# A change to a kernel

A Trainium2 kernel in raw Bass. Each change is traced through the code before it is run; then its result is given, and at the end why.

## The inputs

From the reference program:

~~~python
kernel_name = 'mk_adaln_ffn_d2_seqx_r8_7d9d22'
~~~

The reference program's inputs, by name, type and shape:

~~~text
x: float32 [64, 32, 512]
itok_B_0_7: int32 [64]
itok_B_2182_4065: int32 [64]
itok_B_6_15: int32 [64]
_lenS: int32 [64]
L0_cond_W_sess: float32 [8, 32, 64]
L0_cond_b_sess: float32 [8, 64]
L0_cond_W2: float32 [64, 32]
L0_cond_b2: float32 [32]
L0_ffn_qweight: int32 [64, 512]
L0_ffn_qzeros: int32 [4, 64]
L0_ffn_scales: float16 [4, 512]
L0_ffn_bias: float16 [512]
L1_cond_base_weight: float32 [512, 512]
L1_cond_base_bias: float32 [512]
L1_cond_lora_A_w: float32 [32, 16, 512]
L1_cond_lora_B_w: float32 [32, 512, 16]
L1_ffn_W: float32 [512, 512]
L1_ffn_b: float32 [512]
L1_ffn_A: float32 [512, 32]
L1_ffn_Bmat: float32 [32, 512]
L1_ffn_LiMEs: float32 [8, 32]
~~~

## The kernel

This version passes the check below. Parts that the changes do not touch are left out, as marked.

~~~python
from contextlib import ExitStack
import concourse.bass as bass
from concourse import mybir
F32 = mybir.dt.float32
F32R = mybir.dt.float32r
F16 = mybir.dt.float16
I32 = mybir.dt.int32
ALU = mybir.AluOpType
ACT = mybir.ActivationFunctionType
AX = mybir.AxisListType
P = 128
def adaln_ffn_program(nc, x, sess_ids, seq_lens, lora_ids, chan_counts, W_sess, b_sess, W2, b2,
                      qweight, qzeros, scales, bias16_in, Wb, bb, lora_A, lora_B, W, b, A, Bmat, LiMEs, out):
    NB, C, D = x.shape
    NT = NB * C // P
    BT = P // C
    NS, _, HID = W_sess.shape
    NA, RK, _ = lora_A.shape
    KC = D // P
    R32, NE = A.shape[1], LiMEs.shape[0]
    RH = BT * RK
    NZ = 2 * NE + R32
    ZW = 64
    AZW = RH + ZW
    NX = 2 * KC + 1
    EPS, WEPS = 1e-6, 1e-9
    DEPTH = 3
    x_rows = x.rearrange("b c t -> (b c) t")
    out_rows = out.rearrange("b c t -> (b c) t")
    L_hi_dram = nc.dram_tensor("L_hi_dram", [NA * RK, D], F32).ap()
    L_lo_dram = nc.dram_tensor("L_lo_dram", [NA * RK, D], F32).ap()
    L_z_dram = nc.dram_tensor("L_z_dram", [NA * RK, 2 * ZW], F32).ap()
    with ExitStack() as ctx:
        def sb(name, shape, dt):
            return ctx.enter_context(nc.sbuf_tensor(name, shape, dt))
        def sem(name):
            return ctx.enter_context(nc.semaphore(name))
        x_all = sb("x_all", [P, NT, D], F32)
        xT_all = sb("xT_all", [P, NT, NX, P], F32R)
        ATG = sb("ATG", [P, 2, KC, D], F32R)
        WT = sb("WT", [P, 2, KC, D], F32R)
        Wbs = sb("Wbs", [P, 2, KC, D], F32R)
        xT = sb("xT", [P, 2, NX, P], F32R)
        az = sb("az", [P, 2 * KC * 2 * AZW], F32R)
        gel = sb("gel", [P, 2, D], F32)
# ... lines 46 to 49 left out
        f16 = sb("f16", [P, D], F16)
        mask16 = sb("mask16", [P, D], F16)
        iota16 = sb("iota16", [P, D], F16)
        bias16 = sb("bias16", [P, D], F16)
        wsel = sb("wsel", [P, 2, HID], F32)
        wbd = sb("wbd", [P, 2, BT, HID], F32)
        lz = sb("lz", [P, 2, 2 * ZW], F32R)
        cz = sb("cz", [P, NZ], F32)
        zall = sb("zall", [P, NT, NZ], F32)
        Bstk = sb("Bstk", [P, D], F32R)
        Rz = sb("Rz", [P, 2, KC, ZW], F32R)
        ident = sb("ident", [P, P], F32)
        ident16 = sb("ident16", [P, P], F16)
        ids_i = sb("ids_i", [P, 4, NB], I32)
# ... lines 64 to 66 left out
        hmask = sb("hmask", [P, BT, RK], F32)
# ... lines 68 to 76 left out
        bsess = sb("bsess", [P, NT * 2], F32)
# ... lines 78 to 83 left out
        hmf = sb("hmf", [P, RH], F32)
        hs = sb("hs", [P, 2, P], F32)
# ... lines 86 to 101 left out
        azv = az[:, :].rearrange("p (b k s w) -> p b k s w", b=2, k=KC, s=2)
# ... lines 103 to 106 left out
        BD = gel[:, 0, :]
        zw = gel[:, 1, :].rearrange("p (t r) -> p t r", t=NT)
        rt = x1s[:, :, :].rearrange("p a (b n) -> p (a b) n", n=NT * NE)
        lrow = sb("lrow", [P, R32], F32)
        rowsel = sb("rowsel", [P, 2], F32)
        zlo = sb("zlo", [P, AZW], F32)
        zsum = sb("zsum", [P, RH], F32)
        bm_raw = x1s[:, 0, :]
        f32r_row = x1s[:, 1, :].bitcast(F32R)
        onehot, b_raw = hs[0:NS, 0, 0:NB], hs[0:NS, 1, 0:HID]
        li_raw = hmf[0:NE, 0:R32]
        qz_i = x1s[:, 1, 0:D // 8].bitcast(I32)
        fAT = x1s[0:R32, 1, :].rearrange("r (j p) -> r j p", j=KC)
        ps = [ctx.enter_context(nc.psum_tensor(f"ps{i}", [P, D], F32)) for i in range(7)]
        ps_ct = ctx.enter_context(nc.psum_tensor("ps_ct", [P, 2 * D], F16))
        ps_hid, ps_c, ps_f, ps_x, ps_z = ps[0:2], ps[2], ps[3], ps[4], ps[5]
        ps_s = ps[6]
        z_banks = ps_x, ps_z
        def main_bank(u):
            return ps[(u + 2) % 4]
        names_dma = ["ids", "w2", "bsess_in", "W", "fA", "li", "q", "qz", "sc", "bias", "lA", "lB", "Wb", "bb",
                     "crow_in", "bz_in", "Bm", "lrow", "x0", "x1", "x2", "x3"]
        dma = {n: sem("dma_" + n) for n in names_dma}
        s_L_st = [sem("L_stored0"), sem("L_stored1")]
        s_const, s_ids, s_deq, s_setup_ps, s_setup_hi, s_setup_lo = (sem(n) for n in (
            "const_ready", "ids_ready", "dequant_done", "setup_psum", "setup_hi", "setup_lo"))
        s_lB_hi, s_lB_lo, s_Wb_hi, s_Wb_lo = (sem(n) for n in ("lB_hi", "lB_lo", "Wb_hi", "Wb_lo"))
        s_sp, s_sv = sem("small_psum"), sem("small_evac")
        s_chain = sem("dve_chain")
        s_bbB = sem("bbB_ready")
        s_bst = sem("Bmat_split")
        s_pool = sem("pool_chain")
        s_masks, s_zlo, s_zsum = sem("masks_ready"), sem("z_lo_copied"), sem("h_summed")
# ... lines 140 to 142 left out
        s_lzd = [sem("lz_in0"), sem("lz_in1")]
        s_idxw, s_idxl, s_wbd, s_az = sem("idxw_ready"), sem("idxl_ready"), sem("wbd_ready"), sem("az_ready")
        s_hid, s_gelu, s_cond, s_mask, s_c16, s_ctp, s_cT, s_ffn, s_f16, s_b16, s_x1, s_xTp, s_hi, s_lo = (
            sem(n) for n in ("hid_psum", "gelu_done", "cond_psum", "tmask", "c16_ready", "ct_psum", "cT_ready",
                             "ffn_psum", "f16_ready", "f16_biased", "x1_ready", "x1T_psum", "x1T_hi", "x1T_lo"))
        s_hz, s_hm, s_hh, s_hs, s_hTp, s_hT, s_l48, s_zh = (
            sem(n) for n in ("hz_psum", "h_masked", "h_hi", "hs_ready", "hT_psum", "hT_ready", "z_psum", "z_ready"))
        s_x1st = [sem("x1_stored0"), sem("x1_stored1")]
        s_xTst = [sem("xT_stored0"), sem("xT_stored1")]
# ... lines 152 to 158 left out
        BSESS, LIT, D2, GZ, CZ, CROW = 1, 2, 3, 4, 5, 6
        R_MAX, R_SCALE, R_LOGITS, R_DIFF, R_W, R_WT = 1, 2, 3, 4, 5, 6
        class Step:
            def __init__(self, k, c):
                self.k, self.c = k, c
            def on(self, s):
                return not isinstance(self.k, int) or 0 <= self.c - s < NT
            def tile(self, s, plus=0):
                return 2 * self.k + (self.c - s + plus)
            def half(self, s, plus=0):
                return self.k + ((self.c - s) // 2 + plus)
            def par(self, s):
                return (self.c - s) % 2
            def past(self, s, back):
                return not isinstance(self.k, int) or self.c - s - back >= 0
        FIRST = DEPTH + 2
        LAST = NT - 1
        def run_phase_a(eng, body):
            for n in range(FIRST):
                body(Step(0, n))
            with eng.Fori(0, (LAST - FIRST) // 2) as k:
                body(Step(k, FIRST))
                body(Step(k, FIRST + 1))
            for n in range(LAST, NT + DEPTH):
                body(Step(0, n))
        def row(v):
            return v.rearrange("(a n) -> a n", a=1)
        @block.sync
        def _(sp):
            for i, ids in enumerate((sess_ids, seq_lens, lora_ids, chan_counts)):
                sp.dma_start(ids_i[:, i, :], row(ids).to_broadcast([P, NB])).then_inc(dma["ids"], 16)
            sp.dma_start(W_raw, W.rearrange("(m p) o -> p m o", p=P)).then_inc(dma["W"], 16)
            sp.dma_start(lA_raw, lora_A.rearrange("a r d -> (a r) d").rearrange("(m p) d -> p m d", p=P)).then_inc(dma["lA"], 16)
# ... lines 192 to 212 left out
            def stores(n):
                if n.on(2):
                    sp.wait_ge(s_x1, n.tile(2, 1))
                    sp.dma_start(x_all[:, n.tile(2), :], x1s[:, n.par(2), :]).then_inc(s_x1st[n.par(2)], 16)
                if n.on(3):
                    sp.wait_ge(s_hT, n.tile(3, 1))
                    sp.dma_start(xT_all[:, n.tile(3), :, :].bitcast(F32), xT[:, n.par(3), :, :].bitcast(F32)).then_inc(s_xTst[n.par(3)], 16)
            run_phase_a(sp, stores)
            with sp.Fori(0, NT) as t:
                sp.wait_ge(s_out_r, t + 1)
                sp.dma_start(out_rows[bass.ts(t, P), :], x_all[:, t, :]).then_inc(s_out, 16)
            sp.wait_ge(s_out, 16 * NT)
        @block.gpsimd
        def _(pool):
            count = [0]
            def link(ins):
                count[0] += 1
                ins.then_inc(s_pool, 1)
                pool.wait_ge(s_pool, count[0])
            def band(ap, pattern, width, mult=1, base=0):
                link(nc.gpsimd.affine_select(out=ap, in_=ap, compare_op=ALU.is_ge, fill=0.0, base=base,
                                             pattern=pattern, channel_multiplier=mult))
                link(nc.gpsimd.affine_select(out=ap, in_=ap, compare_op=ALU.is_ge, fill=0.0, base=width - 1 - base,
                                             pattern=[[-s, c] for s, c in pattern], channel_multiplier=-mult))
# ... lines 237 to 255 left out
            def pool_lo(dst, src, hi, got, done):
                pool.wait_ge(*got)
                nc.gpsimd.tensor_tensor(dst, src, hi.bitcast(F32), ALU.subtract).then_inc(done, 1)
            for j in range(KC):
                pool_lo(Wbs[:, 1, j, :], Wb_raw[:, j, :], Wbs[:, 0, j, :], (s_Wb_hi, j + 1), s_Wb_lo)
# ... lines 261 to 263 left out
            def gather_w(n, s):
                t, par = n.tile(s), n.par(s)
                if n.past(s, 2):
                    pool.wait_ge(s_wg[par], 16 * n.half(s))
                    pool.wait_ge(s_wbd, n.tile(s, -1))
                nc.gpsimd.tensor_copy(idxw[:, par:par + 1], idx_w[:, bass.ds(t, 1)]).then_inc(s_idxw, 1)
                pool.wait_ge(s_idxw, n.tile(s, 1))
                pool.sem_inc(s_gate, 1)
                nc.gpsimd.indirect_dma_start(
                    wsel[:, par, :], None, W_sess.rearrange("s c h -> (s c) h"),
                    bass.IndirectOffsetOnAxis(idxw[:, par:par + 1], 0)).then_inc(s_wg[par], 16)
            def make_wbd(n, s):
                t, par = n.tile(s), n.par(s)
                pool.wait_ge(s_wg[par], 16 * n.half(s, 1))
                if n.past(s, 2):
                    pool.wait_ge(s_hid, 2 * n.tile(s, -1))
                nc.gpsimd.tensor_tensor(
                    wbd[:, par, :, :], wsel[:, par, :].unsqueeze(1).to_broadcast([P, BT, HID]),
                    mch[:, t, :].unsqueeze(2).to_broadcast([P, BT, HID]), ALU.mult).then_inc(s_wbd, 1)
            def gather_a(n, s):
                t, par = n.tile(s), n.par(s)
                if n.past(s, 2):
                    pool.wait_ge(s_hz, n.tile(s, -1))
                for j in range(BT):
                    a = pool.value_load(ids_i[0:1, 2, bass.ds(4 * t + j, 1)], min_val=0, max_val=NA - 1)
                    last = nc.gpsimd.tensor_copy(
                        azv[:, par, :, :, RK * j:RK * j + RK],
                        ATG[:, :, :, bass.ds(a * RK, RK)].rearrange("p s k w -> p k s w"))
                    if j < BT - 1:
                        last.then_inc(s_pool, 1)
                last.then_inc(s_az, 1)
            def gather_lz(n, s):
                t, par = n.tile(s), n.par(s)
                if n.past(s, 2):
                    pool.wait_ge(s_lzd[par], 16 * n.half(s))
                    pool.wait_ge(s_l48, n.tile(s, -1))
                nc.gpsimd.tensor_copy(idxl[:, par:par + 1], idx_l[:, bass.ds(t, 1)]).then_inc(s_idxl, 1)
                pool.wait_ge(s_idxl, n.tile(s, 1))
                pool.sem_inc(s_gate, 1)
                nc.gpsimd.indirect_dma_start(
                    lz[:, par, :].bitcast(F32), None, L_z_dram,
                    bass.IndirectOffsetOnAxis(idxl[:, par:par + 1], 0)).then_inc(s_lzd[par], 16)
            pool.wait_ge(s_ids, 1)
            gather_w(Step(0, 0), 0)
            make_wbd(Step(0, 0), 0)
            def gathers(n):
                if n.on(-1):
                    gather_w(n, -1)
                if isinstance(n.k, int) and n.c == 2:
                    pool.wait_ge(s_setup_lo, 2 * KC)
                    pool.wait_ge(s_sv, GZ)
                    for m in range(2):
                        pool.wait_ge(s_L_st[m], 16 * 3 * 2)
                if n.on(2):
                    gather_lz(n, 2)
                    gather_a(n, 2)
                if n.on(-1):
                    make_wbd(n, -1)
            run_phase_a(pool, gathers)
            for par in range(2):
                pool.wait_ge(s_lzd[par], 16 * NT // 2)
            pool.wait_ge(s_hz, NT)
            def gather_L(t, u, reader=None):
                if reader is not None:
                    pool.wait_ge(s_main, reader)
                nc.gpsimd.tensor_copy(idxl[:, u:u + 1], idx_l[:, bass.ds(t, 1)]).then_inc(s_li, 1)
                pool.wait_ge(s_li, t + 1)
                pool.sem_inc(s_gate, 1)
                nc.gpsimd.indirect_dma_start(L_rows[u][:, 0, :].bitcast(F32), None, L_hi_dram,
                                             bass.IndirectOffsetOnAxis(idxl[:, u:u + 1], 0)).then_inc(s_lhd[u], 16)
                nc.gpsimd.indirect_dma_start(L_rows[u][0:RH, 1, :].bitcast(F32), None, L_lo_dram,
                                             bass.IndirectOffsetOnAxis(idxl[0:RH, u:u + 1], 0)).then_inc(s_lld[u], 16)
            gather_L(0, 0)
            gather_L(1, 1)
            pool.wait_ge(s_Gp, KC)
            nc.gpsimd.memset(zp[:, :, 3, 2:R32], 0.0).then_inc(s_zones, 1)
            nc.gpsimd.memset(zp[:, :, 3, 0:2], 1.0).then_inc(s_zones, 1)
            gather_L(2, 2)
            gather_L(3, 3)
# ... lines 343 to 346 left out
        def _(act):
            def copy(dst, src):
                return nc.scalar.activation(dst, src, ACT.Copy)
            act.dma_start(fA[:, :, :], A.rearrange("(p j) r -> p j r", j=KC)).then_inc(dma["fA"], 16)
# ... lines 351 to 363 left out
            act.dma_start(b2col[:, :],
                          b2.rearrange("(n a) -> n a", a=1).unsqueeze(0).to_broadcast([BT, C, 1])).then_inc(dma["w2"], 16)
            act.dma_start(bias16[:, :], row(bias16_in).to_broadcast([P, D])).then_inc(dma["bias"], 16)
            act.dma_start(bm_raw, Bmat.unsqueeze(0).to_broadcast([BT, R32, D])).then_inc(dma["Bm"], 16)
            act.dma_start(bz[:, :], row(b)[:, 0:NE].to_broadcast([P, NE])).then_inc(dma["bz_in"], 16)
            act.dma_start(lrow[:, :], LiMEs.unsqueeze(0).to_broadcast([P // NE, NE, R32])).then_inc(dma["lrow"], 16)
            def setup_hi(k, dst, src):
                act.wait_ge(s_setup_ps, k + 1)
                copy(dst, src).then_inc(s_setup_hi, 1)
            for j in range(KC):
                setup_hi(j, WT[:, 0, j, :], ps[j % 4][:, :])
            act.wait_ge(dma["lB"], 16)
            for j in range(KC):
                copy(lBs[:, 0, j, :].rearrange("p (a r) -> p a r", r=RK), lB_raw[:, :, j, :]).then_inc(s_lB_hi, 1)
            for j in range(KC):
                setup_hi(KC + j, ATG[:, 0, j, :], ps[j % 4][:, :])
            act.wait_ge(dma["Wb"], 16)
            for j in range(KC):
                copy(Wbs[:, 0, j, :], Wb_raw[:, j, :]).then_inc(s_Wb_hi, 1)
            for m in range(KC):
                if m >= 2:
                    act.wait_ge(s_L_st[m % 2], 48)
                act.wait_ge(s_setup_ps, 2 * KC + m + 1)
                copy(L_st[:, m % 2, 0:D], ps[m % 4][:, :]).then_inc(s_setup_hi, 1)
            def stages(n):
                if n.on(2):
                    act.wait_ge(s_ffn, n.tile(2, 1))
                    if n.past(2, 1):
                        act.wait_ge(s_x1, n.tile(2))
                    copy(f16[:, :], ps_f[:, :]).then_inc(s_f16, 1)
                if n.on(3):
                    act.wait_ge(s_hz, n.tile(3, 1))
                    if n.past(3, 1):
                        act.wait_ge(s_zh, n.tile(3))
                    copy(zlo[:, :], ps_z[:, AZW:2 * AZW]).then_inc(s_zlo, 1)
                    act.wait_ge(s_hTp, n.tile(3, 1))
                    copy(xT[:, n.par(3), NX - 1, :], ps_x[:, 0:P]).then_inc(s_hT, 1)
                for p in range(2):
                    if n.on(0):
                        act.wait_ge(s_hid, 2 * n.tile(0) + p + 1)
                        if isinstance(n.k, int) and n.c == 0 and p == 0:
                            act.wait_ge(s_bst, 1)
                            act.wait_ge(s_sv, BSESS)
                        if n.past(0, 1):
                            act.wait_ge(s_cond, n.tile(0))
                        nc.scalar.activation(gel[:, p, :], ps_hid[p][:, :], ACT.Gelu,
                                             bias=bsess[:, bass.ds(2 * n.tile(0) + p, 1)]).then_inc(s_gelu, 1)
                    if p == 0 and n.on(2):
                        act.wait_ge(s_xTp, n.tile(2, 1))
                        if isinstance(n.k, int) and n.c == 2:
                            for m in range(2):
                                act.wait_ge(s_L_st[m], 48 * KC // 2)
                        if n.past(2, 2):
                            act.wait_ge(s_xTst[n.par(2)], 16 * n.half(2))
                            act.wait_ge(s_l48, n.tile(2, -1))
                        copy(xT[:, n.par(2), 0:KC, :].rearrange("p k c -> p (k c)"), ps_x[:, :]).then_inc(s_hi, 1)
            run_phase_a(act, stages)
            act.wait_ge(s_rv, R_LOGITS)
            nc.scalar.activation(rt[:, 1, :], rt[:, 0, :], ACT.Exp).then_inc(s_ra, 1)
            for k in range(2):
                act.wait_ge(s_Gp, k + 1)
                if k == 0:
                    act.wait_ge(s_az, NT)
                copy(ATG[:, 0, k, :], ps[k % 2][:, :]).then_inc(s_Ghi, 1)
            act.wait_ge(s_rv, R_DIFF)
            nc.scalar.activation(rt[:, 3, :], rt[:, 4, :], ACT.Exp, scale=-2.0).then_inc(s_ra, 1)
            for k in range(2, KC):
                act.wait_ge(s_Gp, k + 1)
                copy(ATG[:, 0, k, :], ps[k % 2][:, :]).then_inc(s_Ghi, 1)
            for q in range(4):
                act.wait_ge(s_zTp, q + 1)
                copy(zT[:, 4 * q:4 * q + 4, :].rearrange("p t c -> p (t c)"), z_banks[q % 2][:, :]).then_inc(s_zTs, 1)
            act.wait_ge(s_zTs, 4)
            def fetch(t, u, reader=None):
                if reader is not None:
                    act.wait_ge(s_main, reader)
                copy(xT[:, u % 2, :, :], xT_all[:, bass.ds(t, 1), :, :].rearrange("p t k c -> p (t k) c").bitcast(F32)).then_inc(s_xc, 1)
                copy(zTu[:, u % 2, :], zT[:, t, :].bitcast(F32)).then_inc(s_zc, 1)
            fetch(4, 0)
            fetch(5, 1)
# ... lines 444 to 449 left out
        def _(dve):
            count = [0]
            def link(ins):
                count[0] += 1
                ins.then_inc(s_chain, 1)
                dve.wait_ge(s_chain, count[0])
            def tt(o, a, bb_, op):
                return nc.vector.tensor_tensor(o, a, bb_, op)
            def ts_(o, a, s1, s2, op0, op1=None):
                return nc.vector.tensor_scalar(o, a, s1, s2, op0, op1) if op1 is not None else \
                    nc.vector.tensor_scalar(o, a, s1, None, op0)
            def stt(o, a, s, c, op0, op1):
                return nc.vector.scalar_tensor_tensor(out=o, in0=a, scalar=s, in1=c, op0=op0, op1=op1)
            def lo_of(dst, src, hi):
                return tt(dst, src, hi.bitcast(F32), ALU.subtract)
            dve.wait_ge(s_masks, 1)
            nc.vector.tensor_copy(ident16[:, :], ident[:, :]).then_inc(s_const, 1)
            link(ts_(pid_i[:, 1:2], pid_i[:, 0:1], C - 1, None, ALU.bitwise_and))
            link(ts_(pid_i[:, 2:3], pid_i[:, 0:1], RK - 1, None, ALU.bitwise_and))
# ... lines 469 to 487 left out
            def setup_lo(k, dst, src, hi, eng_sem=s_setup_lo):
                dve.wait_ge(s_setup_hi, k + 1)
                lo_of(dst, src, hi).then_inc(eng_sem, 1)
# ... lines 491 to 504 left out
            link(nc.vector.tensor_copy(liT[:, :], ps_z[0:R32, 0:NE]))
            nc.vector.tensor_copy(fAT[:, :, :].rearrange("r j p -> r (j p)"), ps_s[0:R32, :]).then_inc(s_sv, 1)
            for s in range(2):
                nc.vector.tensor_copy(Rz[:, s, :, 0:NE], WT[:, s, :, 0:NE].bitcast(F32))
# ... lines 509 to 513 left out
            link(nc.vector.tensor_copy(Rz[:, 0, :, NE:2 * NE], d2))
            lo_of(Rz[:, 1, :, NE:2 * NE], d2, Rz[:, 0, :, NE:2 * NE]).then_inc(s_sv, 1)
            dve.wait_ge(dma["bb"], 16)
            bbw = bb_raw[:, :].unsqueeze(2).to_broadcast([P, KC, P])
            link(nc.vector.tensor_copy(bbB[:, 0, :, :], bbw))
            tt(bbB[:, 1, :, :], bbw, bbB[:, 0, :, :].bitcast(F32), ALU.subtract).then_inc(s_bbB, 1)
            dve.wait_ge(s_sp, GZ)
            gz = ps_s[:, 0:KC * ZW].rearrange("p (k w) -> p k w", w=ZW)
            for par in range(2):
# ... lines 523 to 526 left out
                else:
                    g.then_inc(s_sv, 1)
            dve.wait_ge(s_sv, GZ)
            dve.wait_ge(s_lzp, 1)
            for m in range(KC):
# ... lines 532 to 536 left out
                lo_of(L_st[:, m % 2, 2 * D + ZW:2 * D + 2 * ZW], lzp,
                      L_st[:, m % 2, 2 * D:2 * D + ZW]).then_inc(s_setup_lo, 1)
                if m == 0:
                    dve.wait_ge(dma["sc"], 32)
# ... lines 541 to 553 left out
            link(nc.vector.tensor_copy(cz[:, :], ps_s[:, 0:NZ]))
            tt(cz[:, 0:NE], cz[:, 0:NE], bz[:, :], ALU.add).then_inc(s_sv, 1)
            dve.wait_ge(s_sp, CROW)
            dve.wait_ge(dma["crow_in"], 16)
            tt(crow, crow, ps_f[:, :], ALU.add).then_inc(s_sv, 1)
            dve.wait_ge(s_sv, CROW)
            last = slice(3 * R32, P)
            link(nc.vector.tensor_copy(f32r_row[last, :], crow[last, :]))
            link(lo_of(crow[last, :], crow[last, :], f32r_row[last, :]))
            link(ts_(crow[last, :], crow[last, :], rowsel[last, 1:2], None, ALU.mult))
            stt(Bstk[last, :], f32r_row[last, :].bitcast(F32), rowsel[last, 0:1], crow[last, :],
                ALU.mult, ALU.add).then_inc(s_bst, 1)
            dve.wait_ge(dma["w2"], 16 * 3)
            dve.wait_ge(dma["bias"], 16)
            def stages(n):
                if n.on(3):
                    t = n.tile(3)
                    dve.wait_ge(s_zlo, n.tile(3, 1))
                    tt(zsum[:, :], ps_z[:, 0:RH], zlo[:, 0:RH], ALU.add).then_inc(s_zsum, 1)
                    dve.wait_ge(s_zsum, n.tile(3, 1))
                    tt(hmf[:, :], zsum[:, :], hmask[:, :, :].rearrange("p j r -> p (j r)"), ALU.mult).then_inc(s_hm, 1)
                    dve.wait_ge(s_hm, n.tile(3, 1))
                    if n.past(3, 1):
                        dve.wait_ge(s_hTp, t)
                    nc.vector.tensor_copy(hs[:, 0, 0:RH].bitcast(F32R), hmf[:, :]).then_inc(s_hh, 1)
                    dve.wait_ge(s_hh, n.tile(3, 1))
                    tt(hs[:, 0, RH:2 * RH], hmf[:, :], hs[:, 0, 0:RH], ALU.subtract).then_inc(s_hs, 1)
                if n.on(2):
                    t, par = n.tile(2), n.par(2)
                    dve.wait_ge(s_f16, n.tile(2, 1))
                    tt(f16[:, :], f16[:, :], bias16[:, :], ALU.add).then_inc(s_b16, 1)
                    dve.wait_ge(s_b16, n.tile(2, 1))
                    if n.past(2, 2):
                        dve.wait_ge(s_x1st[par], 16 * n.half(2))
                        dve.wait_ge(s_xTp, n.tile(2, -1))
                    tt(x1s[:, par, :], x_all[:, t, :], f16[:, :], ALU.add).then_inc(s_x1, 1)
                if n.on(1):
                    t = n.tile(1)
                    dve.wait_ge(s_mask, n.tile(1, 1))
                    dve.wait_ge(s_cond, n.tile(1, 1))
                    if n.past(1, 1):
                        dve.wait_ge(s_ctp, t)
                    stt(c16[:, :].rearrange("p (e w) -> p w e", e=8), ps_c[:, :].rearrange("p (w e) -> p w e", e=8),
                        b2col[:, :], mask16[:, :].rearrange("p (w e) -> p w e", e=8), ALU.add, ALU.mult).then_inc(s_c16, 1)
                    dve.wait_ge(s_ctp, n.tile(1, 1))
                    if n.past(1, 1):
                        dve.wait_ge(s_ffn, t)
                    nc.vector.tensor_copy(cT16[:, :], ps_ct[:, 0:D]).then_inc(s_cT, 1)
                if n.on(0):
                    if n.past(0, 1):
                        dve.wait_ge(s_c16, n.tile(0))
                    ts_(mask16[:, :], iota16[:, :], sel[:, 1, bass.ds(n.tile(0), 1)], None, ALU.is_lt).then_inc(s_mask, 1)
                if n.on(2):
                    par = n.par(2)
                    dve.wait_ge(s_hi, n.tile(2, 1))
                    lo_of(xT[:, par, KC:2 * KC, :].rearrange("p k c -> p (k c)"), ps_x[:, :],
                          xT[:, par, 0:KC, :].rearrange("p k c -> p (k c)")).then_inc(s_lo, 1)
                if n.on(3):
                    dve.wait_ge(s_l48, n.tile(3, 1))
                    tt(zall[:, n.tile(3), :], ps_z[:, RH:RH + NZ], zlo[:, RH:RH + NZ], ALU.add).then_inc(s_zh, 1)
            run_phase_a(dve, stages)
            dve.wait_ge(s_zh, NT)
            link(tt(zall[:, :, :], zall[:, :, :], cz[:, :].unsqueeze(1).to_broadcast([P, NT, NZ]), ALU.add))
            for par in range(2):
                dve.wait_ge(s_x1st[par], 16 * NT // 2)
            steps = [0]
            def signal(ins):
                steps[0] += 1
                ins.then_inc(s_rv, 1)
                dve.wait_ge(s_rv, steps[0])
            ne3 = [P, NT, NE]
            def v(i):
                return rt[:, i, :].rearrange("p (t e) -> p t e", e=NE)
            def col(i):
                return rt[:, 7, i * NT:(i + 1) * NT]
            def bc(ap):
                return ap.unsqueeze(2).to_broadcast(ne3)
# ... lines 631 to 658 left out
            for k in range(2):
                dve.wait_ge(s_Ghi, k + 1)
                lo_of(ATG[:, 1, k, :], ps[k % 2][:, :], ATG[:, 0, k, :]).then_inc(s_Glo, 1)
            dve.wait_ge(dma["lrow"], 16)
            link(tt(BD.rearrange("p (t r) -> p t r", t=NT), blk[:, :, 0:1].to_broadcast([P, NT, R32]),
# ... lines 664 to 672 left out
            for k in range(2, KC):
                dve.wait_ge(s_Ghi, k + 1)
                lo_of(ATG[:, 1, k, :], ps[k % 2][:, :], ATG[:, 0, k, :]).then_inc(s_Glo, 1)
            dve.wait_ge(s_rp, 3)
            signal(nc.vector.tensor_copy(rt[:, 5, :].rearrange("p (n a) -> p n a", a=2),
# ... lines 678 to 687 left out
            def finish(t, u):
                dve.wait_ge(s_main, t + 1)
                tt(x_all[:, t, :], x_all[:, t, :], main_bank(u)[:, :], ALU.add).then_inc(s_out_r, 1)
# ... lines 691 to 694 left out
        def _(pe):
            mm = nc.tensor.matmul
            def split_product(dst, lhs, rhs, start=True, stop=True):
                n = 0
                for j in range(KC):
                    for a, c in ((0, 0), (0, 1), (1, 0)):
                        last = mm(dst, lhs(a, j), rhs(c, j), start=start and n == 0, stop=stop and n == 3 * KC - 1)
                        n += 1
                return last
# ... lines 704 to 723 left out
            pe.wait_ge(dma["fA"], 16)
            pe.wait_ge(s_sv, BSESS)
            nc.tensor.transpose(ps_z[0:R32, 0:NE], li_raw[:, :], ident[0:NE, 0:NE])
            for j in range(KC):
                last = nc.tensor.transpose(ps_s[0:R32, j * P:(j + 1) * P], fA[:, j, :], ident[:, :])
            last.then_inc(s_sp, 1)
            pe.wait_ge(s_sv, LIT)
            for j in range(KC):
                last = mm(ps_s[:, j * NE:(j + 1) * NE], fAT[:, j, :], liT[:, :], start=j == 0, stop=j == KC - 1,
                          skip_group_check=True)
            last.then_inc(s_sp, 1)
            pe.wait_ge(s_sv, D2)
            pe.wait_ge(s_Wb_lo, KC)
            for k in range(KC):
# ... lines 738 to 745 left out
            for m in range(KC):
                pe.wait_ge(s_setup_lo, KC + m + 1)
                rows = slice(m * P, (m + 1) * P)
                last = split_product(ps[m % 4][:, :], lambda a, j: lBs[:, a, j, rows], lambda a, j: WT[:, a, j, :])
                last.then_inc(s_setup_ps, 1)
            pe.wait_ge(s_bbB, 1)
            pe.wait_ge(s_sv, GZ)
            last = split_product(ps_s[:, 0:ZW], lambda a, j: bbB[:, a, j, :], lambda a, j: Rz[:, a, j, :])
            last.then_inc(s_sp, 1)
            pe.wait_ge(s_setup_lo, 3 * KC)
            last = split_product(ps_f[:, :], lambda a, j: bbB[:, a, j, :], lambda a, j: WT[:, a, j, :])
            last.then_inc(s_sp, 1)
            pe.wait_ge(s_sv, CROW)
            pe.wait_ge(dma["w2"], 16 * 3)
            pe.wait_ge(dma["x0"], 16)
            pe.wait_ge(s_deq, 1)
            def hidden(n, p):
                t = n.tile(0)
                if p == 0:
                    pe.wait_ge(s_wbd, n.tile(0, 1))
                if n.past(0, 1):
                    pe.wait_ge(s_gelu, 2 * t + (p - 1))
                mm(ps_hid[p][:, :], wbd[:, n.par(0), 2 * p:2 * p + 2, :].rearrange("p a h -> p (a h)"),
                   x_all[:, t, :], start=True, stop=True).then_inc(s_hid, 1)
            def stages(n):
                if isinstance(n.k, int) and n.c == 3:
                    for g in ("x1", "x2", "x3"):
                        pe.wait_ge(dma[g], 16)
                if n.on(3):
                    t, par = n.tile(3), n.par(3)
                    pe.wait_ge(s_lo, n.tile(3, 1))
                    pe.wait_ge(s_az, n.tile(3, 1))
                    if n.past(3, 1):
                        pe.wait_ge(s_zh, t)
                    for k in range(KC):
                        if k == KC - 1:
                            for kk in range(KC):
                                mm(ps_z[:, 0:AZW], xT[:, par, KC + kk, :], azv[:, par, kk, 0, :],
                                   start=False, stop=False, skip_group_check=True)
                        last = mm(ps_z[:, 0:2 * AZW], xT[:, par, k, :], azv[:, par, k, :, :].rearrange("p s w -> p (s w)"),
                                  start=k == 0, stop=k == KC - 1, skip_group_check=True)
                    last.then_inc(s_hz, 1)
                if n.on(1):
                    t = n.tile(1)
                    pe.wait_ge(s_gelu, 2 * t + 2)
                    if n.past(1, 1):
                        pe.wait_ge(s_c16, t)
                    for p in range(2):
                        last = mm(ps_c[2 * C * p:2 * C * p + 2 * C, :], W2bd[:, :, :].rearrange("p a s -> p (a s)"),
                                  gel[:, p, :], start=True, stop=True)
                    last.then_inc(s_cond, 1)
                if n.on(3):
                    pe.wait_ge(s_hs, n.tile(3, 1))
                    nc.tensor.transpose(ps_x[:, 0:P], hs[:, 0, :], ident[:, :]).then_inc(s_hTp, 1)
                if n.on(0):
                    hidden(n, 0)
                if n.on(2):
                    t, par = n.tile(2), n.par(2)
                    pe.wait_ge(s_x1, n.tile(2, 1))
                    if n.past(2, 1):
                        pe.wait_ge(s_hT, t)
                    for k in range(KC):
                        last = nc.tensor.transpose(ps_x[:, k * P:(k + 1) * P], x1s[:, par, k * P:(k + 1) * P], ident[:, :])
                    last.then_inc(s_xTp, 1)
                if n.on(1):
                    t = n.tile(1)
                    pe.wait_ge(s_c16, n.tile(1, 1))
                    if n.past(1, 1):
                        pe.wait_ge(s_cT, t)
                    for c in range(KC):
                        last = nc.tensor.transpose(ps_ct[:, c * P:(c + 1) * P], c16[:, c * P:(c + 1) * P], ident16[:, :])
                    last.then_inc(s_ctp, 1)
                if n.on(0):
                    hidden(n, 1)
                if n.on(3):
                    par = n.par(3)
                    pe.wait_ge(s_hT, n.tile(3, 1))
                    pe.wait_ge(s_lzd[par], 16 * n.half(3, 1))
                    for c in range(2):
                        last = mm(ps_z[:, RH:AZW], xT[:, par, NX - 1, :], lz[:, par, c * ZW:(c + 1) * ZW],
                                  start=False, stop=c == 1, skip_group_check=True)
                    last.then_inc(s_l48, 1)
                if n.on(1):
                    t = n.tile(1)
                    pe.wait_ge(s_cT, n.tile(1, 1))
                    if n.past(1, 1):
                        pe.wait_ge(s_f16, t)
                    for c in range(KC):
                        last = mm(ps_f[:, :], cT16[:, c * P:(c + 1) * P], W16[:, c, :], start=c == 0, stop=c == KC - 1)
                    last.then_inc(s_ffn, 1)
            run_phase_a(pe, stages)
            def G_rows(k):
                if k >= 2:
                    pe.wait_ge(s_Glo, k - 1)
                split_product(ps[k % 2][:, :], lambda a, j: Wbs[:, a, j, k * P:(k + 1) * P],
                              lambda a, j: WT[:, a, j, :]).then_inc(s_Gp, 1)
            def main_x(u, operands, with_G=False):
                q = 0
                for j in range(KC):
                    if with_G:
                        pe.wait_ge(s_Glo, j + 1)
                    for a, c in ((0, 0), (0, 1), (1, 0)):
                        mm(main_bank(u)[:, :], operands[:, a * KC + j, :], ATG[:, c, j, :], start=q == 0, stop=False)
                        q += 1
            def main_rest(k, u, operands, zt):
                dst = main_bank(u)[:, :]
                pe.wait_ge(s_lhd[u], 16 * k + 16)
                mm(dst, operands[:, NX - 1, :], L_rows[u][:, 0, :], start=False, stop=False)
                pe.wait_ge(s_lld[u], 16 * k + 16)
                mm(dst, operands[0:RH, NX - 1, :], L_rows[u][0:RH, 1, :], start=False, stop=False)
                mm(dst, zt, Bstk[:, :], start=False, stop=True).then_inc(s_main, 1)
            G_rows(0)
            pe.wait_ge(s_rv, R_MAX)
            mm(ps_s[0:2, 0:P], small[:, 0:2], ident[:, :], start=True, stop=True).then_inc(s_rp, 1)
            pe.wait_ge(s_rv, R_SCALE)
            mm(ps_s[:, 0:2], ones2[:, :], small[0:2, 6:8], start=True, stop=True).then_inc(s_rp, 1)
            for k in range(1, KC):
                G_rows(k)
            for par in range(2):
                pe.wait_ge(s_xTst[par], 16 * NT // 2)
            main_x(0, xT_all[:, 0], with_G=True)
            pe.wait_ge(s_rv, R_W)
            nc.tensor.transpose(ps_s[:, 0:P], rt[:, 2, :], ident[:, :]).then_inc(s_rp, 1)
            main_x(1, xT_all[:, 1])
            pe.wait_ge(s_rv, R_WT)
            mm(ps_z[:, :], rt[:, 5, :], BD, start=True, stop=True).then_inc(s_rp, 1)
            main_x(2, xT_all[:, 2])
            main_x(3, xT_all[:, 3])
            pe.wait_ge(s_zones, 2)
            for q in range(4):
# ... lines 876 to 881 left out
                last.then_inc(s_zTp, 1)
            pe.wait_ge(s_bst, 1)
            for u in range(4):
                if u == 0:
# ... lines 886 to 894 left out
INPUTS = ['x', 'itok_B_0_7', 'itok_B_2182_4065', 'itok_B_6_15', '_lenS',
# ... lines 896 to 899 left out
def kernel(**inputs):
# ... lines 901 to 905 left out
    for name in INPUTS:
        a = np.ascontiguousarray(inputs[name])
        arrays["in_" + name] = a
        args.append(nc.dram_tensor("in_" + name, a.shape, mybir.dt.from_np(a.dtype), kind="ExternalInput").ap())
    args.append(nc.dram_tensor("out_0", inputs["x"].shape, mybir.dt.float32, kind="ExternalOutput").ap())
# ... lines 911 to 913 left out
~~~

## The check

Each version is built for the chip and then run in the instruction-level simulator with its race detector on. The run must end, and the outputs must be finite and agree with the reference within bounds. A version can fail by a data race, a semaphore race, a deadlock, NaN or inf, wrong values, a read of memory that it has not written, or a refusal by the build. The simulator fills memory that was never written with NaN and refuses most reads of bytes that still belong to an earlier tile.

## Change 1, to the kernel above

~~~diff
--- before.py
+++ after.py
@@ -121,6 +121,7 @@
         ps_ct = ctx.enter_context(nc.psum_tensor("ps_ct", [P, 2 * D], F16))
         ps_hid, ps_c, ps_f, ps_x, ps_z = ps[0:2], ps[2], ps[3], ps[4], ps[5]
         ps_s = ps[6]
+        z_half = ps_z[:, 0:2 * AZW], ps_z[:, 2 * AZW:4 * AZW]
         z_banks = ps_x, ps_z
         def main_bank(u):
             return ps[(u + 2) % 4]
@@ -280,18 +281,6 @@
                 nc.gpsimd.tensor_tensor(
                     wbd[:, par, :, :], wsel[:, par, :].unsqueeze(1).to_broadcast([P, BT, HID]),
                     mch[:, t, :].unsqueeze(2).to_broadcast([P, BT, HID]), ALU.mult).then_inc(s_wbd, 1)
-            def gather_a(n, s):
-                t, par = n.tile(s), n.par(s)
-                if n.past(s, 2):
-                    pool.wait_ge(s_hz, n.tile(s, -1))
-                for j in range(BT):
-                    a = pool.value_load(ids_i[0:1, 2, bass.ds(4 * t + j, 1)], min_val=0, max_val=NA - 1)
-                    last = nc.gpsimd.tensor_copy(
-                        azv[:, par, :, :, RK * j:RK * j + RK],
-                        ATG[:, :, :, bass.ds(a * RK, RK)].rearrange("p s k w -> p k s w"))
-                    if j < BT - 1:
-                        last.then_inc(s_pool, 1)
-                last.then_inc(s_az, 1)
             def gather_lz(n, s):
                 t, par = n.tile(s), n.par(s)
                 if n.past(s, 2):
@@ -310,13 +299,10 @@
                 if n.on(-1):
                     gather_w(n, -1)
                 if isinstance(n.k, int) and n.c == 2:
-                    pool.wait_ge(s_setup_lo, 2 * KC)
-                    pool.wait_ge(s_sv, GZ)
                     for m in range(2):
                         pool.wait_ge(s_L_st[m], 16 * 3 * 2)
                 if n.on(2):
                     gather_lz(n, 2)
-                    gather_a(n, 2)
                 if n.on(-1):
                     make_wbd(n, -1)
             run_phase_a(pool, gathers)
@@ -385,6 +371,15 @@
                     act.wait_ge(s_L_st[m % 2], 48)
                 act.wait_ge(s_setup_ps, 2 * KC + m + 1)
                 copy(L_st[:, m % 2, 0:D], ps[m % 4][:, :]).then_inc(s_setup_hi, 1)
+            def gelu(n, p):
+                act.wait_ge(s_hid, 2 * n.tile(0) + p + 1)
+                if isinstance(n.k, int) and n.c == 0 and p == 0:
+                    act.wait_ge(s_bst, 1)
+                    act.wait_ge(s_sv, BSESS)
+                if n.past(0, 1):
+                    act.wait_ge(s_cond, n.tile(0))
+                nc.scalar.activation(gel[:, p, :], ps_hid[p][:, :], ACT.Gelu,
+                                     bias=bsess[:, bass.ds(2 * n.tile(0) + p, 1)]).then_inc(s_gelu, 1)
             def stages(n):
                 if n.on(2):
                     act.wait_ge(s_ffn, n.tile(2, 1))
@@ -395,28 +390,35 @@
                     act.wait_ge(s_hz, n.tile(3, 1))
                     if n.past(3, 1):
                         act.wait_ge(s_zh, n.tile(3))
-                    copy(zlo[:, :], ps_z[:, AZW:2 * AZW]).then_inc(s_zlo, 1)
+                    copy(zlo[:, :], z_half[n.par(3)][:, AZW:2 * AZW]).then_inc(s_zlo, 1)
+                if n.on(0):
+                    gelu(n, 0)
+                if n.on(2):
+                    act.wait_ge(s_xTp, n.tile(2, 1))
+                    if isinstance(n.k, int) and n.c == 2:
+                        for m in range(2):
+                            act.wait_ge(s_L_st[m], 48 * KC // 2)
+                    if n.past(2, 2):
+                        act.wait_ge(s_xTst[n.par(2)], 16 * n.half(2))
+                        act.wait_ge(s_l48, n.tile(2, -1))
+                    copy(xT[:, n.par(2), 0:KC, :].rearrange("p k c -> p (k c)"), ps_x[:, :]).then_inc(s_hi, 1)
+                if n.on(2):
+                    t, par = n.tile(2), n.par(2)
+                    if isinstance(n.k, int) and n.c == 2:
+                        act.wait_ge(s_setup_lo, 2 * KC)
+                        act.wait_ge(s_sv, GZ)
+                    if n.past(2, 2):
+                        act.wait_ge(s_hz, n.tile(2, -1))
+                    for j in range(BT):
+                        a = act.value_load(ids_i[0:1, 2, bass.ds(4 * t + j, 1)], min_val=0, max_val=NA - 1)
+                        last = copy(azv[:, par, :, :, RK * j:RK * j + RK],
+                                    ATG[:, :, :, bass.ds(a * RK, RK)].rearrange("p s k w -> p k s w").bitcast(F32))
+                    last.then_inc(s_az, 1)
+                if n.on(0):
+                    gelu(n, 1)
+                if n.on(3):
                     act.wait_ge(s_hTp, n.tile(3, 1))
-                    copy(xT[:, n.par(3), NX - 1, :], ps_x[:, 0:P]).then_inc(s_hT, 1)
-                for p in range(2):
-                    if n.on(0):
-                        act.wait_ge(s_hid, 2 * n.tile(0) + p + 1)
-                        if isinstance(n.k, int) and n.c == 0 and p == 0:
-                            act.wait_ge(s_bst, 1)
-                            act.wait_ge(s_sv, BSESS)
-                        if n.past(0, 1):
-                            act.wait_ge(s_cond, n.tile(0))
-                        nc.scalar.activation(gel[:, p, :], ps_hid[p][:, :], ACT.Gelu,
-                                             bias=bsess[:, bass.ds(2 * n.tile(0) + p, 1)]).then_inc(s_gelu, 1)
-                    if p == 0 and n.on(2):
-                        act.wait_ge(s_xTp, n.tile(2, 1))
-                        if isinstance(n.k, int) and n.c == 2:
-                            for m in range(2):
-                                act.wait_ge(s_L_st[m], 48 * KC // 2)
-                        if n.past(2, 2):
-                            act.wait_ge(s_xTst[n.par(2)], 16 * n.half(2))
-                            act.wait_ge(s_l48, n.tile(2, -1))
-                        copy(xT[:, n.par(2), 0:KC, :].rearrange("p k c -> p (k c)"), ps_x[:, :]).then_inc(s_hi, 1)
+                    copy(xT[:, n.par(3), NX - 1, :], ps_s[:, 0:P]).then_inc(s_hT, 1)
             run_phase_a(act, stages)
             act.wait_ge(s_rv, R_LOGITS)
             nc.scalar.activation(rt[:, 1, :], rt[:, 0, :], ACT.Exp).then_inc(s_ra, 1)
@@ -566,27 +568,22 @@
             dve.wait_ge(dma["w2"], 16 * 3)
             dve.wait_ge(dma["bias"], 16)
             def stages(n):
+                if n.on(2):
+                    dve.wait_ge(s_f16, n.tile(2, 1))
+                    tt(f16[:, :], f16[:, :], bias16[:, :], ALU.add).then_inc(s_b16, 1)
                 if n.on(3):
-                    t = n.tile(3)
                     dve.wait_ge(s_zlo, n.tile(3, 1))
-                    tt(zsum[:, :], ps_z[:, 0:RH], zlo[:, 0:RH], ALU.add).then_inc(s_zsum, 1)
-                    dve.wait_ge(s_zsum, n.tile(3, 1))
-                    tt(hmf[:, :], zsum[:, :], hmask[:, :, :].rearrange("p j r -> p (j r)"), ALU.mult).then_inc(s_hm, 1)
-                    dve.wait_ge(s_hm, n.tile(3, 1))
-                    if n.past(3, 1):
-                        dve.wait_ge(s_hTp, t)
-                    nc.vector.tensor_copy(hs[:, 0, 0:RH].bitcast(F32R), hmf[:, :]).then_inc(s_hh, 1)
-                    dve.wait_ge(s_hh, n.tile(3, 1))
-                    tt(hs[:, 0, RH:2 * RH], hmf[:, :], hs[:, 0, 0:RH], ALU.subtract).then_inc(s_hs, 1)
+                    tt(zsum[:, :], z_half[n.par(3)][:, 0:RH], zlo[:, 0:RH], ALU.add).then_inc(s_zsum, 1)
                 if n.on(2):
                     t, par = n.tile(2), n.par(2)
-                    dve.wait_ge(s_f16, n.tile(2, 1))
-                    tt(f16[:, :], f16[:, :], bias16[:, :], ALU.add).then_inc(s_b16, 1)
                     dve.wait_ge(s_b16, n.tile(2, 1))
                     if n.past(2, 2):
                         dve.wait_ge(s_x1st[par], 16 * n.half(2))
                         dve.wait_ge(s_xTp, n.tile(2, -1))
                     tt(x1s[:, par, :], x_all[:, t, :], f16[:, :], ALU.add).then_inc(s_x1, 1)
+                if n.on(3):
+                    dve.wait_ge(s_zsum, n.tile(3, 1))
+                    tt(hmf[:, :], zsum[:, :], hmask[:, :, :].rearrange("p j r -> p (j r)"), ALU.mult).then_inc(s_hm, 1)
                 if n.on(1):
                     t = n.tile(1)
                     dve.wait_ge(s_mask, n.tile(1, 1))
@@ -595,6 +592,15 @@
                         dve.wait_ge(s_ctp, t)
                     stt(c16[:, :].rearrange("p (e w) -> p w e", e=8), ps_c[:, :].rearrange("p (w e) -> p w e", e=8),
                         b2col[:, :], mask16[:, :].rearrange("p (w e) -> p w e", e=8), ALU.add, ALU.mult).then_inc(s_c16, 1)
+                if n.on(3):
+                    dve.wait_ge(s_hm, n.tile(3, 1))
+                    if n.past(3, 1):
+                        dve.wait_ge(s_hTp, n.tile(3))
+                    nc.vector.tensor_copy(hs[:, 0, 0:RH].bitcast(F32R), hmf[:, :]).then_inc(s_hh, 1)
+                    dve.wait_ge(s_hh, n.tile(3, 1))
+                    tt(hs[:, 0, RH:2 * RH], hmf[:, :], hs[:, 0, 0:RH], ALU.subtract).then_inc(s_hs, 1)
+                if n.on(1):
+                    t = n.tile(1)
                     dve.wait_ge(s_ctp, n.tile(1, 1))
                     if n.past(1, 1):
                         dve.wait_ge(s_ffn, t)
@@ -610,7 +616,7 @@
                           xT[:, par, 0:KC, :].rearrange("p k c -> p (k c)")).then_inc(s_lo, 1)
                 if n.on(3):
                     dve.wait_ge(s_l48, n.tile(3, 1))
-                    tt(zall[:, n.tile(3), :], ps_z[:, RH:RH + NZ], zlo[:, RH:RH + NZ], ALU.add).then_inc(s_zh, 1)
+                    tt(zall[:, n.tile(3), :], z_half[n.par(3)][:, RH:RH + NZ], zlo[:, RH:RH + NZ], ALU.add).then_inc(s_zh, 1)
             run_phase_a(dve, stages)
             dve.wait_ge(s_zh, NT)
             link(tt(zall[:, :, :], zall[:, :, :], cz[:, :].unsqueeze(1).to_broadcast([P, NT, NZ]), ALU.add))
@@ -775,14 +781,14 @@
                     t, par = n.tile(3), n.par(3)
                     pe.wait_ge(s_lo, n.tile(3, 1))
                     pe.wait_ge(s_az, n.tile(3, 1))
-                    if n.past(3, 1):
-                        pe.wait_ge(s_zh, t)
+                    if n.past(3, 2):
+                        pe.wait_ge(s_zh, n.tile(3, -1))
                     for k in range(KC):
                         if k == KC - 1:
                             for kk in range(KC):
-                                mm(ps_z[:, 0:AZW], xT[:, par, KC + kk, :], azv[:, par, kk, 0, :],
+                                mm(z_half[par][:, 0:AZW], xT[:, par, KC + kk, :], azv[:, par, kk, 0, :],
                                    start=False, stop=False, skip_group_check=True)
-                        last = mm(ps_z[:, 0:2 * AZW], xT[:, par, k, :], azv[:, par, k, :, :].rearrange("p s w -> p (s w)"),
+                        last = mm(z_half[par], xT[:, par, k, :], azv[:, par, k, :, :].rearrange("p s w -> p (s w)"),
                                   start=k == 0, stop=k == KC - 1, skip_group_check=True)
                     last.then_inc(s_hz, 1)
                 if n.on(1):
@@ -794,16 +800,13 @@
                         last = mm(ps_c[2 * C * p:2 * C * p + 2 * C, :], W2bd[:, :, :].rearrange("p a s -> p (a s)"),
                                   gel[:, p, :], start=True, stop=True)
                     last.then_inc(s_cond, 1)
-                if n.on(3):
-                    pe.wait_ge(s_hs, n.tile(3, 1))
-                    nc.tensor.transpose(ps_x[:, 0:P], hs[:, 0, :], ident[:, :]).then_inc(s_hTp, 1)
                 if n.on(0):
                     hidden(n, 0)
                 if n.on(2):
                     t, par = n.tile(2), n.par(2)
                     pe.wait_ge(s_x1, n.tile(2, 1))
                     if n.past(2, 1):
-                        pe.wait_ge(s_hT, t)
+                        pe.wait_ge(s_lo, t)
                     for k in range(KC):
                         last = nc.tensor.transpose(ps_x[:, k * P:(k + 1) * P], x1s[:, par, k * P:(k + 1) * P], ident[:, :])
                     last.then_inc(s_xTp, 1)
@@ -818,13 +821,10 @@
                 if n.on(0):
                     hidden(n, 1)
                 if n.on(3):
-                    par = n.par(3)
-                    pe.wait_ge(s_hT, n.tile(3, 1))
-                    pe.wait_ge(s_lzd[par], 16 * n.half(3, 1))
-                    for c in range(2):
-                        last = mm(ps_z[:, RH:AZW], xT[:, par, NX - 1, :], lz[:, par, c * ZW:(c + 1) * ZW],
-                                  start=False, stop=c == 1, skip_group_check=True)
-                    last.then_inc(s_l48, 1)
+                    pe.wait_ge(s_hs, n.tile(3, 1))
+                    if n.past(3, 1):
+                        pe.wait_ge(s_hT, n.tile(3))
+                    nc.tensor.transpose(ps_s[:, 0:P], hs[:, 0, :], ident[:, :]).then_inc(s_hTp, 1)
                 if n.on(1):
                     t = n.tile(1)
                     pe.wait_ge(s_cT, n.tile(1, 1))
@@ -833,6 +833,14 @@
                     for c in range(KC):
                         last = mm(ps_f[:, :], cT16[:, c * P:(c + 1) * P], W16[:, c, :], start=c == 0, stop=c == KC - 1)
                     last.then_inc(s_ffn, 1)
+                if n.on(3):
+                    par = n.par(3)
+                    pe.wait_ge(s_hT, n.tile(3, 1))
+                    pe.wait_ge(s_lzd[par], 16 * n.half(3, 1))
+                    for c in range(2):
+                        last = mm(z_half[par][:, RH:AZW], xT[:, par, NX - 1, :], lz[:, par, c * ZW:(c + 1) * ZW],
+                                  start=False, stop=c == 1, skip_group_check=True)
+                    last.then_inc(s_l48, 1)
             run_phase_a(pe, stages)
             def G_rows(k):
                 if k >= 2:
~~~

### Trace

1. Hunks in order.
- `z_half` splits `ps_z` into columns 0 to 2·AZW and 2·AZW to 4·AZW.
- Pool loses `gather_a`, its uncounted `s_pool` increments, and the waits `s_setup_lo, 2 * KC` and `s_sv, GZ`.
- ACT gains `gelu(n, p)`, reads `z_half[n.par(3)]` into `zlo`, takes over the `azv` gather from `ATG`, and copies hT from `ps_s` at the end of the stage.
- DVE reorders `b16`, `zsum`, `x1`, `hmf`, `c16`, `hs`, and reads `z_half` for `zsum` and `zall`.
- PE writes `z_half[par]`, relaxes the `s_zh` wait by one tile, moves the hs transpose to `ps_s` after `hidden(n, 1)`, gates x1T on `s_lo`, and moves the `s_l48` product to the stage end.

2. Shapes. `4 * t + j` over `range(BT)` gives BT = 4, and the transpose of `hs[:, 0, :]`, filled as 2·RH columns, gives RH = 64. With `ZW = 64`, AZW = 128. Each half is 256 fp32, 1 KiB. `ps0` to `ps6` and `ps_ct` are each 2 KiB wide, so all eight banks are taken and both halves of `ps_z` lie in one bank, over all 128 partitions.

3. Does `start=k == 0` on the other half spoil an open sum? The Trainium skill's PSUM page says such a matmul clears the written bits of the whole bank, not the data. In stage c, PE issues hz(c-3), then l48(c-3), and only in stage c+1 hz(c-2). The l48 matmuls of tile t therefore run before the next clear, and PE matmuls complete in program order. No group is open across a clear, and the values stay whole.

4. The relaxed wait, by number. PE had `pe.wait_ge(s_zh, t)`; now it is `if n.past(3, 2): pe.wait_ge(s_zh, n.tile(3, -1))`.
- Stage 3: hz(0) writes half 0 with no wait.
- Stage 4: hz(1) writes half 1 with no wait; before, it needed `s_zh >= 1`.
- Stage 5: hz(2) writes half 0 after `s_zh >= 1`, which means zall(0) is done.
- A loop trip: hz(t) needs zall(t-2) done. The last, hz(NT-1), needs `s_zh >= NT-2`.

By bytes this is sound, since the half being overwritten has been drained. By bank, zall(t-1) may still be reading.

5. Does another wait order zall(0) before hz(1)? The other gates of hz(1) are `s_lo >= 2` and `s_az >= 2`.
- `s_lo` reaches 2 at DVE stage 3, in the `n.on(2)` block for tile 1. That block stands before `dve.wait_ge(s_l48, ...)` and the zall add, so it does not cover zall.
- `s_az` reaches 2 at ACT stage 3, before `gelu(n, 1)` and before the hT copy. It depends on `s_hz` and x1T, not on `s_zh`.
- ACT `zlo` does wait `s_zh`, but ACT `zlo` of tile 1 comes after hz(1).

Nothing carries zall(0) to hz(1).

6. How near are they in time? At PE stage 3 the last instruction is now l48(0), `.then_inc(s_l48, 1)`. The next PE work is hz(1), because `n.on(3)` opens the stage. The `x1` to `x3` loads were already waited on at stage 3. `s_az >= 2` must hold because l48(0) waits `s_hT >= 1`, whose copy follows the gather on ACT. `s_lo >= 2` comes from the DVE instruction just ahead of zall. So l48(0) releases both DVE's read of `z_half[1]` or `z_half[0]`; with `n.par(3)` at tile 0 it is `z_half[0][:, RH:RH + NZ]`, while PE starts writing `z_half[1]`. These are different columns of one bank and the same quadrants.

7. Is that a conflict? The PSUM page states that a TensorE write and a VectorE access to one bank and quadrant together raise a collision, disjoint columns included, and that hardware does not arbitrate. Ordering must therefore be by bank, and step 5 shows none. The pattern repeats at every tile up to NT-2.

8. Other reads of the bank. ACT `zlo` of tile t and DVE `zsum` both sit between hz(t) and l48(t) in the chain `s_zlo`, `s_zsum`, `s_hm`, `s_hs`, `s_hTp`, `s_hT`, l48. They are ordered against PE on both sides. The zall read alone is exposed.

9. hT through `ps_s`. Setup's last reader, `cz`, precedes `s_sv` CROW, which PE awaits before phase A. Later transposes wait `s_hT >= t`, so the ACT read is over. Router products on `ps_s` wait `s_rv, R_MAX`, behind `s_zh, NT`. The `hs` rewrite waits `s_hTp`, closing that buffer.

10. x1T into `ps_x`: `pe.wait_ge(s_lo, t)` covers DVE's read of tile t-1, and that read follows `s_hi`, ACT's read. Both readers are covered with hT gone from `ps_x`.

11. The gather on ACT. `ids_i` was loaded before `s_ids`, which Pool awaited ahead of `s_wbd`; PE's `s_hid` then reaches ACT's `gelu(n, 0)` before the first `value_load`. `ATG` halves are covered by `s_setup_lo, 2 * KC`. `azv` reuse waits `s_hz >= t-1`, which is tile t-2. Four copies end in one `s_az` increment; the skill gives ScalarE strict FIFO. The operands are SBUF with three free dims, inside the four-dimension form. Later ACT writes to `ATG` follow its own reads after `s_az, NT`.

12. Could the new order hang? In stage c: DVE b16, zsum, x1 need f16 and `zlo` from ACT's opening; PE reaches x1T with x1, then ct with `c16`; ACT's hi needs x1T; hs is issued before DVE's `s_ctp` wait; the hs transpose follows ct; ffn needs `s_cT`, then l48 needs hT. Pool's `s_l48` and `s_hid` waits look a stage or more back. Every wait points to earlier work, so no cycle closes. The removed Pool waits belonged to the gather; the `lz` source still waits on `s_L_st`.

13. Weighing. Values, written bits, deadlock and the moved gather close. What remains is hz(t+1) writing one half of `ps_z` while DVE's zall(t) reads the other: same bank, same quadrants, unordered and released by the same `s_l48` moment. The first meeting is hz(1) against zall(0). The doubt is whether the check judges by bank or by byte, since by byte the accesses are disjoint. The forecast is a PSUM bank conflict, reported as a data race.

Verdict before the run: it fails with a data race (chance of passing: 36 in 100).

### Result

The version failed with a data race.

~~~text
PsumBankConflict: PSUM bank conflict (core 0): DVE READ(ps5) and the earlier PE WRITE(ps5) both use PSUM bank 5, partitions 0-31, and nothing orders them: the earlier instruction is PE instruction #276 and engine DVE is only synchronized with PE instructions through #268.
Prior Instruction I-2500 :  PE Matmult out=[dt.float32@ps5_set+256:[[512, 128], [1, 256]]] in=[dt.float32r@az_set+1792:[[2048, 128], [1, 256]], dt.float32r@xT_set+1536:[[2304, 128], [1, 128]]] start_tensor_calc=False stop_tensor_calc=True tile_size=(128, 128) tile_position=(0, 0)  update:S[hz_psum]++1
Current Instruction I-1776 : DVE TensorTensor wait:S[z_psum]>=1 out=[dt.float32@zall_set:[[768, 128], [1, 48]]] in=[dt.float32@ps5_set+64:[[512, 128], [1, 48]], dt.float32@zlo_set+64:[[128, 128], [1, 48]]] op=AluOpType.add  update:S[z_ready]++1
~~~

## Trying a fix

Steps 4 to 7 found it: PE #276, on `ps5` at offset 256, ends hz(1); DVE's read at offset 64 is zall(0), synchronized only through #268, the last l48(0) matmul. With no printed bank free, `hz` must wait for the preceding tile's `s_zh`.

~~~diff
--- before.py
+++ after.py
@@ -782,6 +782,6 @@
                     pe.wait_ge(s_lo, n.tile(3, 1))
                     pe.wait_ge(s_az, n.tile(3, 1))
-                    if n.past(3, 2):
-                        pe.wait_ge(s_zh, n.tile(3, -1))
+                    if n.past(3, 1):
+                        pe.wait_ge(s_zh, n.tile(3))
                     for k in range(KC):
                         if k == KC - 1:
~~~

Before hz(t), PE now needs t increments of `s_zh`, so zall(t-1) has left the bank. That add needs only l48(t-1) from the stage before, and ACT's `zlo` already waits for the same count, so no cycle forms. The halves, the gather on ACT and the hT transpose in `ps_s` stay. The remaining risk is a second fault in the moved gather or in the tail after phase A, which the early stop at tile 1 hid. Chance of passing: 87 in 100.

The patched version passed the check.

The pass confirms that waiting for the preceding tile's `zall` add closes the conflict, and the check met no second fault behind it; the version was not run on a chip. The patch cures the fault by the bank order needed, but gives up the overlap that `z_half` was to allow. In the forecast, "needs only l48(t-1)" is false: DVE first passes other waits of that stage, such as `dve.wait_ge(s_hi, n.tile(2, 1))`.

## Why change 1 failed

The rule is the Trainium skill's PSUM page: order two engines by bank and quadrant, not by address, even at disjoint columns. The passing kernel protected these lines with `pe.wait_ge(s_zh, t)`, which held every new tile's product until the previous tile had been drained.

On a chip, harm comes when the two overlap: that page reports `PSUM_COLLISION` and mostly wrong data for colliding readers (not run for this kernel).

The trace in hindsight. Steps 4 to 7 decided it, and the run settles the doubt of step 13: the check judges by bank.

Step 6 is loose in "DVE's read of `z_half[1]` or `z_half[0]`", which its own next clause settles as `z_half[0]` at tile 0. Its "l48(0) releases both" and step 13's "released by the same `s_l48` moment" are false for PE: the tile 1 product has no `s_l48` wait; it merely follows that matmul in PE order.

Steps 9 and 11 leaned partly on left-out setup lines, for `ps_s` and for `s_ids`; the patched version keeps the hT transpose and the gather where the change put them, and passes.

To carry over. When a PSUM tile is double-buffered by splitting columns, check whether both halves share a bank and quadrants; if they do, accesses to the two halves from different engines, reads and writes alike, still need an order, and a wait relaxed by one tile may remove the only one.
